# A change to a kernel

A Trainium2 kernel in Tile for eight cores. Each change is traced through the code before it is run; then its result is given, and at the end why.

## The inputs

From the reference program:

~~~python
kernel_name = 'mk_prb_d1_jaxref_r8_4b669b'
~~~

The reference program's inputs, by name, type and shape, before any split over the cores:

~~~text
L0_attn_x: bfloat16 [16, 512, 128]
L0_attn_W_qkv: bfloat16 [128, 3072]
L0_attn_b_qkv: bfloat16 [3072]
L0_attn_W_out: bfloat16 [1024, 128]
L0_attn_b_out: bfloat16 [128]
L0_ffn_wqkv: bfloat16 [2, 128, 1536]
L0_ffn_q_scale: bfloat16 [2, 64]
L0_ffn_k_scale: bfloat16 [2, 64]
L0_ffn_wo: bfloat16 [2, 512, 128]
L0_ffn_ln_g: bfloat16 [2, 128]
L0_ffn_ln_b: bfloat16 [2, 128]
L0_ffn_w1: bfloat16 [2, 128, 682]
L0_ffn_b1: bfloat16 [2, 682]
L0_ffn_w2: bfloat16 [2, 341, 128]
L0_ffn_b2: bfloat16 [2, 128]
~~~

## The kernel

This version passes the check below.

~~~python
import numpy as np
import ml_dtypes
import concourse.bass as bass
from concourse import mybir
BF = mybir.dt.bfloat16
F32 = mybir.dt.float32
ACT = mybir.ActivationFunctionType
ALU = mybir.AluOpType
def input_shard_spec():
    return {"L0_attn_x": (("core_a", "core_b", "hbm"), None, None)}
def _tables():
    D, n, win = 64, 512, 64
    half = np.arange(0, D, 2, dtype=np.float64)
    inv = 1.0 / 10000.0 ** (half / D)
    t = np.arange(n, dtype=np.float64)
    fr = t[:, None] * inv[None, :]
    fr = np.concatenate([fr, fr], -1)
    base = (half + 0.4 * D) / (1.4 * D)
    sc = base[None, :] ** ((t - n // 2) / float(win // 2))[:, None]
    sc = np.concatenate([sc, sc], -1)
    sign = np.where(np.arange(D) < D // 2, -1.0, 1.0)[None, :]
    cos, sin = np.cos(fr), np.sin(fr) * sign
    tabs = [cos * sc, sin * sc, cos / sc, sin / sc]
    out = np.stack([np.concatenate([a.T, a.T], 0) for a in tabs], 1)
    return np.ascontiguousarray(out.astype(np.float32)).astype(ml_dtypes.bfloat16)
def _consts():
    ident = np.eye(128)
    cent = np.eye(128) - 1.0 / 128
    mean = np.full((128, 128), 1.0 / 128)
    sel = np.zeros((128, 4, 128))
    for hp in range(4):
        sel[:64, hp, 2 * hp] = 1
        sel[64:, hp, 2 * hp + 1] = 1
    lm = np.zeros((128, 8, 64))
    p, q = np.arange(128)[:, None], np.arange(64)[None, :]
    bad = np.where(p < 64, q > p, q < p - 64)
    lm[:] = np.where(bad, -30000.0, 0.0)[:, None, :]
    lm[:64, 0, :] = -30000.0
    out = np.concatenate([ident, cent, mean, sel.reshape(128, 512), lm.reshape(128, 512)], 1)
    return np.ascontiguousarray(out.astype(np.float32)).astype(ml_dtypes.bfloat16)
def kernel(tc, ins, outs):
    nc = tc.nc
    V, A, G, P, S = nc.vector, nc.scalar, nc.gpsimd, nc.tensor, nc.sync
    x_d = ins["L0_attn_x"]
    out_d = outs[0]
    tab_d = nc.inline_tensor(_tables(), name="rot_tables")
    con_d = nc.inline_tensor(_consts(), name="consts")
    from contextlib import ExitStack
    with ExitStack() as es:
        es.enter_context(nc.allow_non_contiguous_dma("layouts"))
        es.enter_context(nc.allow_low_precision("bf16"))
        cp = es.enter_context(tc.tile_pool(name="const", bufs=1))
        wk = es.enter_context(tc.tile_pool(name="work", bufs=2))
        ps = es.enter_context(tc.tile_pool(name="psum", bufs=1, space=bass.MemoryType.PSUM))
        dp = es.enter_context(tc.tile_pool(name="dram", bufs=1, space=bass.MemoryType.DRAM))
        def ct(shape, name, dt=BF):
            return cp.tile(shape, dt, name=name)
        x_sb = ct([128, 8, 128], "x_sb")
        con = ct([128, 11 * 128], "con")
        ident, cent, meanm = con[:, 0:128], con[:, 128:256], con[:, 256:384]
        sel = con[:, 384:896].rearrange("p (h m) -> p h m", h=4)
        lmask = con[:, 896:1408]
        wf = [ct([128, 1536], f"wqkv{l}") for l in range(2)]
        wqkv = ct([128, 3072], "wqkv_m")
        scr = ct([4, 4, 32], "scr")
        tab = wk.tile([128, 4, 512], BF, name="tab", tag="oT", bufs=2)
        vrow = ct([23, 128], "vrow")
        b1r = ct([2, 682], "b1r")
        wo = [ct([128, 4, 128], f"wo{l}") for l in range(2)]
        w1 = [ct([128, 682], f"w1_{l}") for l in range(2)]
        FB = [(0, 114), (114, 114), (228, 113)]
        w2 = [ct([114, 3, 128], f"w2_{l}") for l in range(2)]
        wout = ct([128, 8, 128], "wout")
        def load_x(b):
            S.dma_start(out=x_sb[:, 4 * b:4 * b + 4, :], in_=x_d[b, :, :].rearrange("(p k) c -> p k c", k=4))
        def load_ffn(l):
            S.dma_start(out=wo[l][:], in_=ins["L0_ffn_wo"][l, :, :].rearrange("(h p) c -> p h c", p=128))
            S.dma_start(out=w1[l][:], in_=ins["L0_ffn_w1"][l, :, :])
            S.dma_start(out=w2[l][:, 0:2, :], in_=ins["L0_ffn_w2"][l, 0:228, :].rearrange("(j p) c -> p j c", p=114))
            S.dma_start(out=w2[l][0:113, 2, :], in_=ins["L0_ffn_w2"][l, 228:341, :])
        G.dma_start(out=vrow[0:8, :], in_=ins["L0_attn_b_qkv"][0:1024].rearrange("(h p) -> h p", p=128))
        G.dma_start(out=vrow[8:16, :], in_=ins["L0_attn_b_qkv"][2048:3072].rearrange("(h p) -> h p", p=128))
        G.dma_start(out=vrow[16:17, :], in_=ins["L0_attn_b_out"][:].rearrange("(o p) -> o p", o=1))
        G.dma_start(out=vrow[17:19, :], in_=ins["L0_ffn_ln_g"][:, :])
        G.dma_start(out=vrow[19:21, :], in_=ins["L0_ffn_ln_b"][:, :])
        G.dma_start(out=vrow[21:23, :], in_=ins["L0_ffn_b2"][:, :])
        load_x(0)
        S.dma_start(out=con[:, 0:128], in_=con_d[:, 0:128])
        load_x(1)
        S.dma_start(out=scr[0:2, 0:2, :], in_=ins["L0_ffn_q_scale"][:, :].rearrange("l (t d) -> l t d", t=2))
        S.dma_start(out=scr[2:4, 0:2, :], in_=ins["L0_ffn_k_scale"][:, :].rearrange("l (t d) -> l t d", t=2))
        S.dma_start(out=wf[0][:], in_=ins["L0_ffn_wqkv"][0, :, :])
        S.dma_start(out=tab[:], in_=tab_d[:, :, :])
        S.dma_start(out=wqkv[:, 0:2048], in_=ins["L0_attn_W_qkv"][:, 0:2048])
        S.dma_start(out=wqkv[:, 2048:], in_=ins["L0_attn_W_qkv"][:, 2048:])
        S.dma_start(out=con[:, 128:], in_=con_d[:, 128:])
        load_ffn(0)
        S.dma_start(out=b1r[:], in_=ins["L0_ffn_b1"][:, :])
        S.dma_start(out=wf[1][:], in_=ins["L0_ffn_wqkv"][1, :, :])
        S.dma_start(out=wout[:], in_=ins["L0_attn_W_out"][:, :].rearrange("(h p) c -> p h c", p=128))
        load_ffn(1)
        eps = ct([128, 1], "eps", F32)
        V.memset(eps[:], 1e-5)
        def prep_scales():
            rep = ct([4, 2, 2, 2, 32], "screp")
            for hf in range(2):
                V.tensor_copy(out=rep[:, 0, hf, :, :], in_=scr[:, 0:2, :])
                V.tensor_copy(out=rep[:, 1, hf, 0, :], in_=scr[:, 1, :])
                V.tensor_copy(out=rep[:, 1, hf, 1, :], in_=scr[:, 0, :])
            sp_ = ps.tile([128, 2, 4], F32, name="scp", tag="m", bufs=4)
            for q in range(2):
                P.matmul(sp_[:, q, :], rep[:, q, :, :, :].rearrange("p h t d -> p (h t d)"), ident[0:4, 0:4],
                         start=True, stop=True)
            V.tensor_copy(out=scf[:], in_=sp_[:])
            prep_tab(0)
        scf = ct([128, 2, 4], "scf", F32)
        def prep_tab(l):
            t = ct([128, 4, 512], f"ltab{l}")
            for i in range(4):
                col = 2 * (i // 2) + l
                V.tensor_scalar(out=t[:, i, :], in0=tab[:, i, :], scalar1=scf[:, i % 2, col:col + 1], scalar2=None, op0=ALU.mult)
            ltab.append(t)
        ltab = []
        wrot = []
        def prep_wrot(l, eng):
            wr = ct([128, 1024], f"wrot{l}")
            sv = wf[l][:, 0:1024].rearrange("p (h t d) -> p h t d", t=2, d=32)
            dv = wr[:, :].rearrange("p (h t d) -> p h t d", t=2, d=32)
            eng.tensor_copy(out=dv[:, :, 0, :], in_=sv[:, :, 1, :])
            eng.tensor_copy(out=dv[:, :, 1, :], in_=sv[:, :, 0, :])
            wrot.append(wr)
        fvec = ct([128, 23], "fvec", F32)
        vecb = ct([128, 23], "vecb")
        obias = ct([128, 1], "obias", F32)
        b1f = [ct([114, 6], f"b1f{l}", F32) for l in range(2)]
        def prep_vecs():
            vp = ps.tile([128, 24], BF, name="vecp", tag="m", bufs=4)
            P.transpose(vp[:, 0:23], vrow[:, :], ident[0:23, 0:23])
            V.tensor_copy(out=fvec[:, :], in_=vp[:, 0:23])
            V.tensor_copy(out=vecb[:], in_=vp[:, 0:23])
        def prep_mlp(l):
            bp1 = ps.tile([114, 6, 2], F32, name="b1p", tag="m", bufs=4)
            for j, (o, n) in enumerate(FB):
                for g in range(2):
                    c = slice(g * 341 + o, g * 341 + o + n)
                    P.matmul(bp1[0:n, 2 * j + g, 0:1], w1[l][:, c], vecb[:, 19 + l:20 + l], start=True, stop=False)
                    P.matmul(bp1[0:n, 2 * j + g, 0:1], b1r[:, c], ident[0:2, l:l + 1], start=False, stop=True)
            V.tensor_copy(out=b1f[l][:, 0:4], in_=bp1[:, 0:4, 0])
            V.tensor_copy(out=b1f[l][0:113, 4:6], in_=bp1[0:113, 4:6, 0])
            V.tensor_scalar(out=w1[l][:], in0=w1[l][:], scalar1=fvec[:, 17 + l:18 + l], scalar2=None, op0=ALU.mult)
        def prep_out():
            bp = ps.tile([128, 1], F32, name="bp", tag="m", bufs=4)
            for hp in range(8):
                P.matmul(bp[:], wout[:, hp, :], vecb[:, 8 + hp:9 + hp], start=(hp == 0), stop=(hp == 7))
            V.tensor_scalar(out=obias[:], in0=bp[:], scalar1=fvec[:, 16:17], scalar2=fvec[:, 22:23], op0=ALU.add, op1=ALU.add)
        xnT = ct([128, 2, 512], "xnT")
        xT = [xnT, ct([128, 2, 512], "xT1", F32)]
        hT = ct([128, 2, 516], "hT")
        st = ct([128, 8, 6], "st", F32)
        mv = ct([128, 8, 2], "mv", F32)
        rs = ct([128, 8], "rs", F32)
        xn = wk.tile([128, 8, 128], BF, name="xn", tag="otm", bufs=2)
        A.preload_act_table_set("natural_log_exp_and_others")
        G.memset(hT[64:128, :, 0:1], 0.0)
        for b in range(2):
            sl = slice(4 * b, 4 * b + 4)
            for k in range(4 * b, 4 * b + 4):
                V.bn_stats(out=st[:, k, :], in_=x_sb[:, k, :])
                V.bn_aggr(out=mv[:, k, :], in_=st[:, k, :])
            A.activation(out=rs[:, sl], in_=mv[:, sl, 1], func=ACT.Ln, bias=eps[:])
            A.activation(out=rs[:, sl], in_=rs[:, sl], func=ACT.Exp, scale=-0.5)
            tp = ps.tile([128, 512], BF, name="tp", tag=f"f{b}", bufs=2)
            for k in range(4 * b, 4 * b + 4):
                V.tensor_scalar(out=xn[:, k, :], in0=x_sb[:, k, :], scalar1=mv[:, k, 0:1], scalar2=rs[:, k:k + 1],
                                op0=ALU.subtract, op1=ALU.mult)
                P.transpose(tp[:, (k % 4) * 128:(k % 4 + 1) * 128], xn[:, k, :], ident)
            tv = tp[:].rearrange("c (k p) -> c p k", k=4)
            V.tensor_copy(out=hT[0:64, b, 0:512].rearrange("c (p k) -> c p k", k=4), in_=tv[0:64])
            V.tensor_copy(out=hT[64:128, b, 1:513].rearrange("c (p k) -> c p k", k=4), in_=tv[64:128])
            A.copy(out=xnT[:, b, :].rearrange("c (p k) -> c p k", k=4), in_=tv)
        prep_scales()
        prep_wrot(0, G)
        prep_vecs()
        va_l = [ct([128, 4, 8, 65], f"va_l{b}") for b in range(2)]
        va_m = [ct([128, 4, 8, 65], f"va_m{i}") for i in range(2)]
        for t in va_l + va_m:
            G.memset(t[:, :, :, 64:65], 1.0)
        va_s = [ct([128, 4, 520], f"va_s{b}") for b in range(2)]
        for t in va_s:
            G.memset(t[0:64, 0, :], 0.0)
        qk = [[ct([128, 576], f"qk{b}_{j}") for j in range(8)] for b in range(2)]
        for b in range(2):
            for j in range(4, 8):
                G.memset(qk[b][j][:, 0:64], 0.0)
        rdr = [[[dp.tile([8, 512], BF, name=f"rdr{l}{b}{g}") for g in range(2)] for b in range(2)] for l in range(2)]
        cnt = [0]
        cur = [0]
        def f_tile(shape, name, dt=F32):
            return ps.tile(shape, dt, name=name, tag=f"f{cur[0]}", bufs=2)
        def m_tile(shape, name, dt=F32):
            return ps.tile(shape, dt, name=name, tag="m", bufs=4)
        def s_tile(name):
            return ps.tile([128, 512], F32, name=name, tag="m", bufs=4)
        nosync = mybir.DependencyInfo(mybir.DependencyClass.NoSync, mybir.DependencyReason.DATA)
        fence = {"since": [], "last": None}
        def actx(*a, **k):
            ins = A.activation(*a, **k).ins
            if fence["last"] is not None:
                tc.add_manual_dep(ins, fence["last"], nosync, reason="act table order")
            fence["since"].append(ins.name)
            return ins
        def gelu_begin():
            fence["block"] = []
        def gelu(**k):
            ins = A.activation(func=ACT.Gelu, **k).ins
            for nm in (fence["since"] if not fence["block"] else fence["block"][-1:]):
                tc.add_manual_dep(ins, nm, nosync, reason="act table order")
            fence["block"].append(ins.name)
        def gelu_end():
            pre = A.preload_act_table_set("natural_log_exp_and_others").ins
            tc.add_manual_dep(pre, fence["block"][-1], nosync, reason="act table order")
            fence["last"] = pre.name
            fence["since"] = []
        hT1 = ct([128, 2, 512], "hT1")
        G.memset(hT1[64:128, :, 0:1], 0.0)
        fin = []
        mine = [ct([128, 512], f"mine{b}") for b in range(2)]
        every = [dp.tile([128, 8, 512], BF, name="every0"), ct([128, 8, 512], "every1")]
        FBN = FB
        def ffn_attn(l, b, hin, xin):
            def rot_tile(j):
                pa = f_tile([128, 512], "pa")
                P.matmul(pa[:], wf[l][:, j * 128:(j + 1) * 128], hin[:, b, 0:512], start=True, stop=True)
                pb = f_tile([128, 512], "pb")
                P.matmul(pb[:], wrot[l][:, j * 128:(j + 1) * 128], hin[:, b, 0:512], start=True, stop=True)
                sq = wk.tile([128, 512], BF, name=f"sq{b}", bufs=5)
                actx(out=sq[:], in_=pa[:], func=ACT.Square)
                ti = 0 if j < 4 else 2
                t1 = wk.tile([128, 512], BF, name="t1", bufs=3)
                t2 = wk.tile([128, 512], BF, name="t2", bufs=3)
                V.tensor_tensor(out=t1[:], in0=pa[:], in1=ltab[l][:, ti, :], op=ALU.mult)
                V.tensor_tensor(out=t2[:], in0=pb[:], in1=ltab[l][:, ti + 1, :], op=ALU.mult)
                t3 = qk[b][j][:, 0:512] if j < 4 else qk[b][j][:, 64:576]
                G.tensor_tensor(out=t3, in0=t1[:], in1=t2[:], op=ALU.add)
                return sq, t3
            def norm_chain(g, sqs):
                ss = f_tile([128, 512], "ss")
                for i in range(4):
                    P.matmul(ss[:], sel[:, i, :], sqs[i][:], start=(i == 0), stop=(i == 3))
                ssc = wk.tile([8, 512], F32, name="ssc", bufs=1)
                V.tensor_scalar(out=ssc[:], in0=ss[0:8, :], scalar1=1e-24, scalar2=None, op0=ALU.max)
                actx(out=ssc[:], in_=ssc[:], func=ACT.Ln)
                rr = wk.tile([8, 512], BF, name="rr", bufs=2)
                actx(out=rr[:], in_=ssc[:], func=ACT.Exp, scale=-0.5)
                dr = rdr[l][b][g]
                S.dma_start(out=dr[:, :], in_=rr[:])
                rb = wk.tile([128, 4, 512], BF, name="rb", bufs=2)
                for hf in range(2):
                    src = dr[:, :].rearrange("(j t) n -> t j n", t=2)[hf:hf + 1, :, :]
                    S.dma_start(out=rb[hf * 64:(hf + 1) * 64, :, :], in_=src.to_broadcast([64, 4, 512]))
                return rb
            def apply_norm(rb, trs):
                for i in range(4):
                    V.tensor_tensor(out=trs[i], in0=trs[i], in1=rb[:, i, :], op=ALU.mult)
            def scores(hp):
                pt = wk.tile([128, 2, 512], BF, name="ptl", tag=f"ptl{b}", bufs=2)
                sp = [f_tile([128, 512], f"sl{i}") for i in range(2)]
                for i in range(2):
                    P.matmul(sp[i][:], ident, lmask, start=True, stop=False)
                for w in range(8):
                    for i in range(2):
                        pr = slice(i * 64, (i + 1) * 64)
                        P.matmul(sp[i][:, w * 64:(w + 1) * 64], qk[b][4 + hp][pr, w * 64:w * 64 + 128],
                                 qk[b][hp][pr, w * 64:(w + 1) * 64], start=False, stop=(w == 7))
                for i in range(2):
                    actx(out=pt[:, i, :], in_=sp[i][:], func=ACT.Exp, scale=8.0)
                return pt[:].rearrange("p i (w q) -> p i w q", q=64)
            def values(hp, pv):
                for i in range(2):
                    h = 2 * hp + i
                    op = f_tile([128, 4, 65], "opl")
                    for m in range(4):
                        vv = va_s[b][:, m, h * 65:(h + 1) * 65]
                        P.matmul(op[0:64, m, :], pv[:, i, 2 * m, :], vv, start=True, stop=True)
                        P.matmul(op[64:128, m, :], pv[:, i, 2 * m + 1, :], va_l[b][:, m, h, :], start=True, stop=True)
                    rl = wk.tile([128, 4], F32, name="rl", bufs=4)
                    V.reciprocal(out=rl[:], in_=op[:, :, 64])
                    V.tensor_tensor(out=otok[:, :, h, :], in0=op[:, :, 0:64],
                                    in1=rl[:].unsqueeze(2).to_broadcast([128, 4, 64]), op=ALU.mult)
            rbs, trs = [], []
            for g in range(2):
                sqs = []
                trs.append([])
                for j in (2 * g, 2 * g + 4, 2 * g + 1, 2 * g + 5):
                    sq, t3 = rot_tile(j)
                    sqs.append(sq)
                    trs[g].append(t3)
                    yield 1.3
                rbs.append(norm_chain(g, sqs))
                if g == 0:
                    for k in range(4):
                        vp = f_tile([128, 512], "vp")
                        P.matmul(vp[:], hin[:, b, k * 128:(k + 1) * 128], wf[l][:, 1024:1536], start=True, stop=True)
                        actx(out=va_l[b][:, k, :, 0:64], in_=vp[:].rearrange("p (h d) -> p h d", d=64), func=ACT.Copy)
                        if k % 2:
                            yield 0.8
                    vflat = va_l[b][:].rearrange("p k h d -> p k (h d)")
                    S.dma_start(out=va_s[b][0:64, 1:4, :], in_=vflat[64:128, 0:3, :])
                    S.dma_start(out=va_s[b][64:128, :, :], in_=vflat[0:64, :, :])
            apply_norm(rbs[0], trs[0])
            yield 1.0
            otok = wk.tile([128, 4, 8, 64], BF, name="otok", bufs=2)
            p0 = scores(0)
            yield 1.2
            p1 = scores(1)
            yield 1.2
            apply_norm(rbs[1], trs[1])
            values(0, p0)
            yield 1.2
            p2 = scores(2)
            yield 1.2
            values(1, p1)
            yield 1.0
            p3 = scores(3)
            yield 1.2
            values(2, p2)
            yield 1.0
            values(3, p3)
            yield 1.0
            oT = wk.tile([128, 4, 512], BF, name="oT", tag="oT", bufs=2)
            for qb in range(0, 4, 2):
                tp = f_tile([128, 4, 2, 128], "tpl", BF)
                for q2 in range(2):
                    for hp in range(4):
                        P.transpose(tp[:, hp, q2, :], otok[:, qb + q2, 2 * hp:2 * hp + 2, :].rearrange("p h d -> p (h d)"), ident)
                V.tensor_copy(out=oT[:, :, qb * 128:(qb + 2) * 128], in_=tp[:].rearrange("p h q t -> p h (q t)"))
            yield 1.5
            wp = f_tile([128, 512], "wp")
            for hp in range(4):
                P.matmul(wp[:], wo[l][:, hp, :], oT[:, hp, :], start=(hp == 0), stop=(hp == 3))
            x1 = wk.tile([128, 512], F32, name="x1", bufs=2)
            V.tensor_tensor(out=x1[:], in0=wp[:], in1=xin[:, b, :], op=ALU.add)
            h2 = wk.tile([128, 512], BF, name="h2", tag="h2", bufs=2)
            G.memset(h2[64:128, 0:1], 0.0)
            V.tensor_copy(out=h2[0:64, :], in_=x1[0:64, :])
            V.tensor_copy(out=h2[64:128, 1:512], in_=x1[64:128, 0:511])
            hc = f_tile([128, 512], "hc")
            P.matmul(hc[:], cent, h2[:], start=True, stop=True)
            sq2 = wk.tile([128, 512], BF, name="sq2", bufs=2)
            actx(out=sq2[:], in_=hc[:], func=ACT.Square)
            vr = f_tile([128, 512], "vr")
            P.matmul(vr[:], meanm, sq2[:], start=True, stop=True)
            lr = wk.tile([128, 512], F32, name="lr", bufs=1)
            actx(out=lr[:], in_=vr[:], func=ACT.Ln, bias=eps[:])
            actx(out=lr[:], in_=lr[:], func=ACT.Exp, scale=-0.5)
            hn = wk.tile([128, 512], BF, name="hn", bufs=2)
            V.tensor_tensor(out=hn[:], in0=hc[:], in1=lr[:], op=ALU.mult)
            state[(l, b)] = (x1, hn)
            yield 4.0
        state = {}
        def mlp_stage(l, b):
            x1, hn = state[(l, b)]
            act = wk.tile([114, 3, 512], BF, name="act", bufs=2)
            for j, (o, n) in enumerate(FB):
                gp = f_tile([128, 512], "gp")
                P.matmul(gp[0:n, :], w1[l][:, 341 + o:341 + o + n], hn[:], start=True, stop=True)
                ge = wk.tile([128, 512], BF, name="ge", bufs=3)
                gelu(out=ge[0:n, :], in_=gp[0:n, :], bias=b1f[l][0:n, 2 * j + 1:2 * j + 2])
                ap_ = f_tile([128, 512], "ap_")
                P.matmul(ap_[0:n, :], w1[l][:, o:o + n], hn[:], start=True, stop=True)
                V.scalar_tensor_tensor(out=act[0:n, j, :], in0=ap_[0:n, :], scalar=b1f[l][0:n, 2 * j:2 * j + 1],
                                       in1=ge[0:n, :], op0=ALU.add, op1=ALU.mult)
            return act
        def mlp_out(l, b, act):
            x1, hn = state[(l, b)]
            if l == 0:
                yp = f_tile([128, 512], "yp")
                for j, (o, n) in enumerate(FB):
                    P.matmul(yp[:], w2[l][0:n, j, :], act[0:n, j, :], start=(j == 0), stop=(j == 2))
                V.scalar_tensor_tensor(out=xT[1][:, b, :], in0=yp[:], scalar=fvec[:, 21:22], in1=x1[:],
                                       op0=ALU.add, op1=ALU.add)
                V.tensor_copy(out=hT1[0:64, b, :], in_=xT[1][0:64, b, :])
                G.tensor_copy(out=hT1[64:128, b, 1:512], in_=xT[1][64:128, b, 0:511])
            else:
                xb = wk.tile([128, 512], BF, name="xb", tag="h2", bufs=2)
                V.tensor_scalar(out=xb[:], in0=x1[:], scalar1=obias[:], scalar2=None, op0=ALU.add)
                fin.append((b, xb, act))
        def finish(b, xb, act):
            cur[0] = b
            yp = f_tile([128, 4, 128], "yfin")
            for k in range(4):
                P.matmul(yp[:, k, :], xb[:, k::4], ident, start=True, stop=False)
                for j, (o, n) in enumerate(FB):
                    P.matmul(yp[:, k, :], act[0:n, j, k::4], w2[1][0:n, j, :], start=False, stop=(j == 2))
            V.tensor_tensor(out=mine[b][:].rearrange("p (k c) -> p k c", k=4), in0=yp[:], in1=ypart[:, 4 * b:4 * b + 4, :], op=ALU.add)
        def lockstep(gens, skew):
            gs = [[skew * b, g, b] for b, g in enumerate(gens)]
            t = 0.0
            while gs:
                e = min(gs, key=lambda e: e[0])
                cur[0] = e[2]
                try:
                    e[0] += next(e[1])
                except StopIteration:
                    gs.remove(e)
                    continue
                nt = min([e[0] for e in gs])
                if nt > t:
                    yield nt - t
                    t = nt
        def ffn_pair(skew0, skew1):
            yield from lockstep([ffn_attn(0, b, hT, xT[0]) for b in range(2)], skew0)
            yield 2.0
            gelu_begin()
            acts = []
            for b in range(2):
                cur[0] = b
                acts.append(mlp_stage(0, b))
            gelu_end()
            for b in range(2):
                cur[0] = b
                mlp_out(0, b, acts[b])
            yield 2.0
            def last(b):
                yield from ffn_attn(1, b, hT1, xT[1])
                gelu_begin()
                act = mlp_stage(1, b)
                gelu_end()
                mlp_out(1, b, act)
                yield 4.0
            yield from lockstep([last(b) for b in range(2)], skew1)
        ypart = ct([128, 8, 128], "ypart", F32)
        SOFF = {0: 0, 1: 512, 3: 896, 2: 1024}
        def mha():
            otms = {}
            def vproj(u):
                b, hh = divmod(u, 2)
                for k in range(4):
                    vp = m_tile([128, 512], "vpm")
                    P.matmul(vp[:], xnT[:, b, k * 128:(k + 1) * 128], wqkv[:, 2048 + hh * 512:2048 + (hh + 1) * 512],
                             start=True, stop=True)
                    actx(out=va_m[u % 2][:, k, :, 0:64], in_=vp[:].rearrange("p (h d) -> p h d", d=64), func=ACT.Copy)
                    if k % 2:
                        yield 1.0
            def proj(n):
                b, hp = divmod(n, 8)
                qp = m_tile([128, 512], "qp")
                P.matmul(qp[:], wqkv[:, hp * 128:(hp + 1) * 128], xnT[:, b, :], start=True, stop=True)
                qs = wk.tile([128, 512], BF, name="qs", bufs=3)
                V.tensor_scalar(out=qs[:], in0=qp[:], scalar1=fvec[:, hp:hp + 1], scalar2=None, op0=ALU.add)
                kp = m_tile([128, 512], "kp")
                P.matmul(kp[:], wqkv[:, 1024 + hp * 128:1024 + (hp + 1) * 128], xnT[:, b, :], start=True, stop=True)
                ks = wk.tile([128, 512], BF, name="ks", bufs=3)
                actx(out=ks[:], in_=kp[:], func=ACT.Copy)
                return qs, ks
            def values(n, pt):
                u = n // 4
                if u not in otms:
                    otms[u] = wk.tile([128, 4, 8, 64], BF, name="otm", tag="otm", bufs=2)
                for i in range(2):
                    h = 2 * (n % 4) + i
                    op = m_tile([128, 4, 65], "opm")
                    for qb in range(4):
                        for kb in range(qb + 1):
                            o = SOFF[kb] + (qb - kb) * 128
                            P.matmul(op[:, qb, :], pt[:, i, o:o + 128], va_m[u % 2][:, kb, h, :], start=(kb == 0), stop=(kb == qb))
                    rl = wk.tile([128, 4], F32, name="rlm", bufs=4)
                    V.reciprocal(out=rl[:], in_=op[:, :, 64])
                    V.tensor_tensor(out=otms[u][:, :, h, :], in0=op[:, :, 0:64],
                                    in1=rl[:].unsqueeze(2).to_broadcast([128, 4, 64]), op=ALU.mult)
            def outproj(u):
                b, hh = divmod(u, 2)
                otm = otms[u]
                oT = wk.tile([128, 4, 512], BF, name="oTm", bufs=1)
                for qb in range(0, 4, 2):
                    tp = m_tile([128, 4, 2, 128], "tpm", BF)
                    for q2 in range(2):
                        for hp in range(4):
                            P.transpose(tp[:, hp, q2, :], otm[:, qb + q2, 2 * hp:2 * hp + 2, :].rearrange("p h d -> p (h d)"), ident)
                    V.tensor_copy(out=oT[:, :, qb * 128:(qb + 2) * 128], in_=tp[:].rearrange("p h q t -> p h (q t)"))
                    yield 0.9
                yp = m_tile([128, 4, 128], "ym")
                for k in range(4):
                    for hp in range(4):
                        P.matmul(yp[:, k, :], oT[:, hp, k::4], wout[:, 4 * hh + hp, :], start=(hp == 0), stop=(hp == 3))
                prev = x_sb[:, 4 * b:4 * b + 4, :] if hh == 0 else ypart[:, 4 * b:4 * b + 4, :]
                V.tensor_tensor(out=ypart[:, 4 * b:4 * b + 4, :], in0=yp[:], in1=prev, op=ALU.add)
                yield 0.5
            qk_next = proj(0)
            yield 0.8
            yield from vproj(0)
            pt_prev = None
            for n in range(16):
                qs, ks = qk_next
                pt = wk.tile([128, 2, 1280], BF, name="ptm", bufs=2)
                for u in range(3):
                    kbs = [(0, 0, 512)] if u == 0 else [(1, 0, 384), (3, 384, 128)] if u == 1 else [(2, 0, 256)]
                    w = 256 if u == 2 else 512
                    sp = [s_tile(f"sm{i}") for i in range(2)]
                    for kb, off, m in kbs:
                        for i in range(2):
                            pr = slice(i * 64, (i + 1) * 64)
                            P.matmul(sp[i][:, off:off + m], ks[pr, kb * 128:(kb + 1) * 128], qs[pr, kb * 128:512],
                                     start=True, stop=True)
                    for i in range(2):
                        actx(out=pt[:, i, u * 512:u * 512 + w], in_=sp[i][:, 0:w], func=ACT.Exp, scale=0.125)
                    for kb, off, m in kbs:
                        dv = pt[:, :, u * 512 + off:u * 512 + off + 128]
                        G.affine_select(out=dv, in_=dv, pattern=[[0, 2], [1, 128]], compare_op=ALU.is_ge,
                                        fill=0.0, base=0, channel_multiplier=-1)
                    if u == 0 and n < 15:
                        qk_next = proj(n + 1)
                    yield 1.1
                if pt_prev is not None:
                    values(n - 1, pt_prev)
                    yield 1.3
                pt_prev = pt
                if n == 0:
                    prep_tab(1)
                    prep_mlp(0)
                    prep_wrot(1, G)
                if n == 2:
                    prep_mlp(1)
                    prep_out()
                if n % 4 == 0 and n:
                    yield from outproj(n // 4 - 1)
                if n % 4 == 2 and n < 14:
                    yield from vproj(n // 4 + 1)
            values(15, pt_prev)
            yield 1.0
            yield from outproj(3)
        def weave(*gens):
            live = [[t0, g, sc, i] for i, (g, t0, sc) in enumerate(gens)]
            while live:
                e = min(live, key=lambda e: e[0])
                cur[0] = e[3]
                try:
                    e[0] += next(e[1]) * e[2]
                except StopIteration:
                    live.remove(e)
        weave((ffn_pair(4.0, 8.0), 0.0, 1.0), (mha(), 0.0, 0.76))
        for a in fin:
            finish(*a)
        with tc.collective(replica_groups=[list(range(8))], shared_outs=[e[:] for e in every], sems=2) as cc:
            for b in range(2):
                cc.remote_dma_broadcast_einops(every[b][:], mine[b][:], remote_sem=cc.sems[b], repeat="R p f -> S p R f")
            for b in range(2):
                cc.wait_inc(cc.sems[b], 16, acquire=[every[b][:]])
                for r4 in range(2):
                    S.dma_start(out=out_d[b + 8 * r4:b + 8 * r4 + 7:2, :, :].rearrange("r (p k) c -> p r (k c)", k=4),
                                in_=every[b][:, 4 * r4:4 * r4 + 4, :])
~~~

## The check

Each version is built for the chip and then run in the instruction-level simulator with its race detector on. The run must end, and the outputs must be finite and agree with the reference within bounds. A version can fail by a data race, a semaphore race, a deadlock, NaN or inf, wrong values, a read of memory that it has not written, or a refusal by the build. The simulator fills memory that was never written with NaN and refuses most reads of bytes that still belong to an earlier tile. Tile gives a tile its slot at its first write; tiles of one tag take their slots in the order in which the code first writes them, while other ready work may be reordered; a deadlock over slots is found when the kernel is built.

## Change 1, to the kernel above

~~~diff
--- before.py
+++ after.py
@@ -50,9 +50,10 @@
         es.enter_context(nc.allow_non_contiguous_dma("layouts"))
         es.enter_context(nc.allow_low_precision("bf16"))
         cp = es.enter_context(tc.tile_pool(name="const", bufs=1))
-        wk = es.enter_context(tc.tile_pool(name="work", bufs=2))
-        ps = es.enter_context(tc.tile_pool(name="psum", bufs=1, space=bass.MemoryType.PSUM))
         dp = es.enter_context(tc.tile_pool(name="dram", bufs=1, space=bass.MemoryType.DRAM))
+        inner = es.enter_context(ExitStack())
+        wk = inner.enter_context(tc.tile_pool(name="work", bufs=2))
+        ps = inner.enter_context(tc.tile_pool(name="psum", bufs=1, space=bass.MemoryType.PSUM))
         def ct(shape, name, dt=BF):
             return cp.tile(shape, dt, name=name)
         x_sb = ct([128, 8, 128], "x_sb")
@@ -224,8 +225,11 @@
         hT1 = ct([128, 2, 512], "hT1")
         G.memset(hT1[64:128, :, 0:1], 0.0)
         fin = []
-        mine = [ct([128, 512], f"mine{b}") for b in range(2)]
-        every = [dp.tile([128, 8, 512], BF, name="every0"), ct([128, 8, 512], "every1")]
+        WID = [512, 514]
+        mine = [ct([128, WID[b]], f"mine{b}") for b in range(2)]
+        every = [dp.tile([128, 8, WID[0]], BF, name="every0"), ct([128, 8, WID[1]], "every1")]
+        recip = ct([128, 256], "recip", F32)
+        exact = [False]
         FBN = FB
         def ffn_attn(l, b, hin, xin):
             def rot_tile(j):
@@ -233,7 +237,7 @@
                 P.matmul(pa[:], wf[l][:, j * 128:(j + 1) * 128], hin[:, b, 0:512], start=True, stop=True)
                 pb = f_tile([128, 512], "pb")
                 P.matmul(pb[:], wrot[l][:, j * 128:(j + 1) * 128], hin[:, b, 0:512], start=True, stop=True)
-                sq = wk.tile([128, 512], BF, name=f"sq{b}", bufs=5)
+                sq = wk.tile([128, 512], BF, name="sq", tag=f"sq{0 if exact[0] else b}", bufs=4)
                 actx(out=sq[:], in_=pa[:], func=ACT.Square)
                 ti = 0 if j < 4 else 2
                 t1 = wk.tile([128, 512], BF, name="t1", bufs=3)
@@ -262,8 +266,38 @@
             def apply_norm(rb, trs):
                 for i in range(4):
                     V.tensor_tensor(out=trs[i], in0=trs[i], in1=rb[:, i, :], op=ALU.mult)
+            def exact_scores(hp):
+                pt = wk.tile([128, 2, 512], BF, name="ptl", bufs=2)
+                for i in range(2):
+                    pr = slice(i * 64, (i + 1) * 64)
+                    for g in range(2):
+                        sp = f_tile([64, 4, 128], "sx")
+                        for w4 in range(4):
+                            w = 4 * g + w4
+                            P.matmul(sp[:, w4, :], qk[b][hp][pr, w * 64:(w + 1) * 64],
+                                     qk[b][4 + hp][pr, w * 64:w * 64 + 128], start=True, stop=True)
+                        sm = wk.tile([64, 4, 128], F32, name="smx", tag="smx", bufs=2)
+                        V.tensor_copy(out=sm[:], in_=sp[:])
+                        G.affine_select(out=sm[:], in_=sm[:], pattern=[[0, 4], [1, 128]], compare_op=ALU.is_ge,
+                                        fill=-1e30, base=0, channel_multiplier=-1)
+                        G.affine_select(out=sm[:], in_=sm[:], pattern=[[0, 4], [-1, 128]], compare_op=ALU.is_ge,
+                                        fill=-1e30, base=64, channel_multiplier=1)
+                        if g == 0:
+                            G.memset(sm[:, 0, 0:64], -1e30)
+                        mx = wk.tile([64, 4], F32, name="mxl", bufs=2)
+                        V.reduce_max(out=mx[:], in_=sm[:], axis=mybir.AxisListType.X)
+                        V.tensor_tensor(out=sm[:], in0=sm[:], in1=mx[:].unsqueeze(2).to_broadcast([64, 4, 128]), op=ALU.subtract)
+                        px = wk.tile([64, 4, 128], BF, name="pxl", tag="pxl", bufs=2)
+                        actx(out=px[:], in_=sm[:], func=ACT.Exp, scale=8.0)
+                        tp = f_tile([128, 4, 64], "tx", BF)
+                        for w4 in range(4):
+                            P.transpose(tp[:, w4, :], px[:, w4, :], ident[0:64, 0:64])
+                        V.tensor_copy(out=pt[:, i, g * 256:(g + 1) * 256].rearrange("p (w q) -> p w q", w=4), in_=tp[:])
+                return pt[:].rearrange("p i (w q) -> p i w q", q=64)
             def scores(hp):
-                pt = wk.tile([128, 2, 512], BF, name="ptl", tag=f"ptl{b}", bufs=2)
+                if exact[0]:
+                    return exact_scores(hp)
+                pt = wk.tile([128, 2, 512], BF, name="ptl", tag=f"ptl{0 if exact[0] else b}", bufs=2)
                 sp = [f_tile([128, 512], f"sl{i}") for i in range(2)]
                 for i in range(2):
                     P.matmul(sp[i][:], ident, lmask, start=True, stop=False)
@@ -283,10 +317,10 @@
                         vv = va_s[b][:, m, h * 65:(h + 1) * 65]
                         P.matmul(op[0:64, m, :], pv[:, i, 2 * m, :], vv, start=True, stop=True)
                         P.matmul(op[64:128, m, :], pv[:, i, 2 * m + 1, :], va_l[b][:, m, h, :], start=True, stop=True)
-                    rl = wk.tile([128, 4], F32, name="rl", bufs=4)
-                    V.reciprocal(out=rl[:], in_=op[:, :, 64])
+                    rl = recip[:, 32 * (2 * l + b) + 4 * h:32 * (2 * l + b) + 4 * h + 4]
+                    V.reciprocal(out=rl, in_=op[:, :, 64])
                     V.tensor_tensor(out=otok[:, :, h, :], in0=op[:, :, 0:64],
-                                    in1=rl[:].unsqueeze(2).to_broadcast([128, 4, 64]), op=ALU.mult)
+                                    in1=rl.unsqueeze(2).to_broadcast([128, 4, 64]), op=ALU.mult)
             rbs, trs = [], []
             for g in range(2):
                 sqs = []
@@ -350,7 +384,7 @@
             actx(out=sq2[:], in_=hc[:], func=ACT.Square)
             vr = f_tile([128, 512], "vr")
             P.matmul(vr[:], meanm, sq2[:], start=True, stop=True)
-            lr = wk.tile([128, 512], F32, name="lr", bufs=1)
+            lr = wk.tile([128, 512], F32, name="lr", tag="lr", bufs=1)
             actx(out=lr[:], in_=vr[:], func=ACT.Ln, bias=eps[:])
             actx(out=lr[:], in_=lr[:], func=ACT.Exp, scale=-0.5)
             hn = wk.tile([128, 512], BF, name="hn", bufs=2)
@@ -392,7 +426,7 @@
                 P.matmul(yp[:, k, :], xb[:, k::4], ident, start=True, stop=False)
                 for j, (o, n) in enumerate(FB):
                     P.matmul(yp[:, k, :], act[0:n, j, k::4], w2[1][0:n, j, :], start=False, stop=(j == 2))
-            V.tensor_tensor(out=mine[b][:].rearrange("p (k c) -> p k c", k=4), in0=yp[:], in1=ypart[:, 4 * b:4 * b + 4, :], op=ALU.add)
+            V.tensor_tensor(out=mine[b][:, 0:512].rearrange("p (k c) -> p k c", k=4), in0=yp[:], in1=ypart[:, 4 * b:4 * b + 4, :], op=ALU.add)
         def lockstep(gens, skew):
             gs = [[skew * b, g, b] for b, g in enumerate(gens)]
             t = 0.0
@@ -464,10 +498,10 @@
                         for kb in range(qb + 1):
                             o = SOFF[kb] + (qb - kb) * 128
                             P.matmul(op[:, qb, :], pt[:, i, o:o + 128], va_m[u % 2][:, kb, h, :], start=(kb == 0), stop=(kb == qb))
-                    rl = wk.tile([128, 4], F32, name="rlm", bufs=4)
-                    V.reciprocal(out=rl[:], in_=op[:, :, 64])
+                    rl = recip[:, 128 + 8 * n + 4 * i:128 + 8 * n + 4 * i + 4]
+                    V.reciprocal(out=rl, in_=op[:, :, 64])
                     V.tensor_tensor(out=otms[u][:, :, h, :], in0=op[:, :, 0:64],
-                                    in1=rl[:].unsqueeze(2).to_broadcast([128, 4, 64]), op=ALU.mult)
+                                    in1=rl.unsqueeze(2).to_broadcast([128, 4, 64]), op=ALU.mult)
             def outproj(u):
                 b, hh = divmod(u, 2)
                 otm = otms[u]
@@ -486,6 +520,28 @@
                 prev = x_sb[:, 4 * b:4 * b + 4, :] if hh == 0 else ypart[:, 4 * b:4 * b + 4, :]
                 V.tensor_tensor(out=ypart[:, 4 * b:4 * b + 4, :], in0=yp[:], in1=prev, op=ALU.add)
                 yield 0.5
+            def exact_probs(qs, ks, pt):
+                for i in range(2):
+                    pr = slice(i * 64, (i + 1) * 64)
+                    for qb in range(4):
+                        w = (qb + 1) * 128
+                        sp = s_tile("sxm")
+                        P.matmul(sp[:, 0:w], qs[pr, qb * 128:w], ks[pr, 0:w], start=True, stop=True)
+                        sm = wk.tile([128, 512], F32, name="smm", tag="smx", bufs=2)
+                        V.tensor_copy(out=sm[:, 0:w], in_=sp[:, 0:w])
+                        G.affine_select(out=sm[:, qb * 128:w], in_=sm[:, qb * 128:w], pattern=[[-1, 128]],
+                                        compare_op=ALU.is_ge, fill=-1e30, base=0, channel_multiplier=1)
+                        mx = wk.tile([128, 1], F32, name="mxm", bufs=2)
+                        V.reduce_max(out=mx[:], in_=sm[:, 0:w], axis=mybir.AxisListType.X)
+                        V.tensor_scalar(out=sm[:, 0:w], in0=sm[:, 0:w], scalar1=mx[:], scalar2=None, op0=ALU.subtract)
+                        px = wk.tile([128, 512], BF, name="pxm", tag="pxl", bufs=2)
+                        actx(out=px[:, 0:w], in_=sm[:, 0:w], func=ACT.Exp, scale=0.125)
+                        tp = m_tile([128, 4, 128], "txm", BF)
+                        for kb in range(qb + 1):
+                            P.transpose(tp[:, kb, :], px[:, kb * 128:(kb + 1) * 128], ident)
+                        for kb in range(qb + 1):
+                            o = SOFF[kb] + (qb - kb) * 128
+                            V.tensor_copy(out=pt[:, i, o:o + 128], in_=tp[:, kb, :])
             qk_next = proj(0)
             yield 0.8
             yield from vproj(0)
@@ -493,7 +549,11 @@
             for n in range(16):
                 qs, ks = qk_next
                 pt = wk.tile([128, 2, 1280], BF, name="ptm", bufs=2)
-                for u in range(3):
+                if exact[0]:
+                    exact_probs(qs, ks, pt)
+                    if n < 15:
+                        qk_next = proj(n + 1)
+                for u in range(0 if exact[0] else 3):
                     kbs = [(0, 0, 512)] if u == 0 else [(1, 0, 384), (3, 384, 128)] if u == 1 else [(2, 0, 256)]
                     w = 256 if u == 2 else 512
                     sp = [s_tile(f"sm{i}") for i in range(2)]
@@ -539,13 +599,44 @@
                 except StopIteration:
                     live.remove(e)
         weave((ffn_pair(4.0, 8.0), 0.0, 1.0), (mha(), 0.0, 0.76))
+        ok = wk.tile([128, 256], F32, name="ok", tag="lr", bufs=1)
+        okc = ct([128, 1], "okc", F32)
+        badb = ct([128, 1], "badb")
+        V.tensor_scalar(out=ok[:], in0=recip[:], scalar1=1e-30, scalar2=None, op0=ALU.is_ge)
+        V.scalar_tensor_tensor(out=ok[:], in0=recip[:], scalar=1e30, in1=ok[:], op0=ALU.is_le, op1=ALU.mult)
+        V.reduce_sum(out=okc[:], in_=ok[:], axis=mybir.AxisListType.X)
+        V.tensor_scalar(out=badb[:], in0=okc[:], scalar1=255.5, scalar2=None, op0=ALU.is_lt)
+        bsum = m_tile([128, 1], "bsum")
+        P.matmul(bsum[:], meanm, badb[:], start=True, stop=True)
+        V.tensor_copy(out=mine[1][:, 512:513], in_=bsum[:])
+        V.memset(mine[1][:, 513:514], 0.0)
         for a in fin:
             finish(*a)
-        with tc.collective(replica_groups=[list(range(8))], shared_outs=[e[:] for e in every], sems=2) as cc:
-            for b in range(2):
-                cc.remote_dma_broadcast_einops(every[b][:], mine[b][:], remote_sem=cc.sems[b], repeat="R p f -> S p R f")
-            for b in range(2):
-                cc.wait_inc(cc.sems[b], 16, acquire=[every[b][:]])
-                for r4 in range(2):
-                    S.dma_start(out=out_d[b + 8 * r4:b + 8 * r4 + 7:2, :, :].rearrange("r (p k) c -> p r (k c)", k=4),
-                                in_=every[b][:, 4 * r4:4 * r4 + 4, :])
+        def exchange():
+            with tc.collective(replica_groups=[list(range(8))], shared_outs=[e[:] for e in every], sems=2) as cc:
+                for b in range(2):
+                    cc.remote_dma_broadcast_einops(every[b][:], mine[b][:], remote_sem=cc.sems[b], repeat="R p f -> S p R f")
+                for b in range(2):
+                    cc.wait_inc(cc.sems[b], 16, acquire=[every[b][:]])
+                    for r4 in range(2):
+                        S.dma_start(out=out_d[b + 8 * r4:b + 8 * r4 + 7:2, :, :].rearrange("r (p k) c -> p r (k c)", k=4),
+                                    in_=every[b][:, 4 * r4:4 * r4 + 4, 0:512])
+        flag = ct([1, 1], "flag", F32)
+        flagi = ct([1, 1], "flagi", mybir.dt.int32)
+        exchange()
+        V.reduce_max(out=flag[:], in_=every[1][0:1, :, 512], axis=mybir.AxisListType.X)
+        V.tensor_scalar(out=flagi[:], in0=flag[:], scalar1=0.0, scalar2=None, op0=ALU.is_gt)
+        inner.close()
+        bad = nc.values_load(flagi[0:1, 0:1], min_val=0, max_val=1)
+        with tc.If(bad > 0):
+            with tc.tile_pool(name="work2", bufs=2) as wk, tc.tile_pool(name="psum2", bufs=1, space=bass.MemoryType.PSUM) as ps:
+                exact[0] = True
+                fence.update(since=[], last=None)
+                del fin[:]
+                for g in (mha(), ffn_pair(0.0, 1e9)):
+                    cur[0] = 1
+                    for _ in g:
+                        pass
+                for a in fin:
+                    finish(*a)
+            exchange()
~~~

### Trace

1. Hunks in order.
 - Pools: `dp` now opens before `wk` and `ps`; those two go into `inner`, closed later.
 - `WID`: `mine1` and `every1` become 514 wide. `recip` is [128,256] F32; `exact` is a Python flag.
 - `sq`: tag `sq{0 if exact[0] else b}`, bufs 5 to 4.
 - `exact_scores`: new tags `smx`, `mxl`, `pxl`, `ptl`; PSUM tiles in `f{cur}`.
 - `scores`: early return when exact. Both `values` write into `recip` instead of `rl` tiles.
 - `lr`: explicit tag. `finish`: slices `mine[b][:, 0:512]`.
 - `exact_probs`, and the `mha` loop that selects it.
 - Tail: flag computation, `exchange()`, `inner.close()`, `values_load`, `tc.If` that retraces `mha()` and `ffn_pair(0.0, 1e9)` with new pools, then a second `exchange()`.

2. Does `sq` with 4 buffers stall on the first, non-exact pass? Each half b has its own tag. Group g makes four sq tiles, and `norm_chain(g, sqs)` is traced before group g+1 calls `rot_tile`. Tile 5 waits for the group-0 `ss` matmuls, whose inputs are tiles 1 to 4, all written. The `ss` slot in `f{b}` comes after the pa/pb of tile 4 and before the pa of tile 5. No cycle here.

3. Are all 256 columns of `recip` written before `V.tensor_scalar(out=ok[:], in0=recip[:], ...)`? FFN: 32*(2l+b)+4h, with l,b in 0..1 and h in 0..7, gives 0..127. MHA: 128+8n+4i, n=0 gives 128..135, n=15, i=1 gives 252..255. `values(15, pt_prev)` covers the last. The FFN writes use op rows 0..127. All bytes are written, and each range is separate.

4. The flag arithmetic: `okc` sums 256 ones, compared with 255.5. `badb` is BF, and `meanm` averages it into `bsum`. The 513th column of `mine1` takes `bsum`, and column 513 is zeroed by memset. `every[1][0:1, :, 512]` exists in SBUF after `wait_inc(..., acquire=[every[b][:]])`. Output reads `0:512`. For ordinary inputs the flag is 0, so the If body is not executed. `ok` takes tag `lr` after the last `lr` tile has its readers traced, so its slot frees.

5. Does untaken code still matter? The body of `with tc.If(bad > 0)` is traced by Python, and its tiles need slots in the schedule. Slot deadlocks are found when the kernel is built, so the body has to be schedulable even though it is never run.

6. Which names do the closures use inside? `with ... as wk` and `as ps` rebind the variables of `kernel`, which `f_tile`, `ffn_attn` and `mha` close over. They therefore see `work2` and `psum2`. PSUM tags `f0`, `f1` (2 each) and `m` (4) make eight banks. `tab`, however, stays a tile of the closed `work` pool, with `tag="oT", bufs=2`.

7. Does the retraced `mha()` touch `tab`? The unchanged lines `if n == 0: prep_tab(1)` have no test of `exact[0]`. `prep_tab` runs `in0=tab[:, i, :]` once more, inside the If. Tag `oT` in `work` is first written as tab, oT(0,0), oT(0,1), oT(1,0), oT(1,1), on two slots. oT(0,1) needs the slot of `tab`. A tile's release depends on all of its accessors, and now one accessor is the `prep_tab(1)` in the If. That If waits on `bad`, on `flagi`, on `exchange()`, on `finish`, on the layer-1 FFN, on layer 0 b=1, on oT(0,1). This closes a circle: oT(0,1) waits for the release of `tab`, and that release waits for oT(0,1).

8. Could the closing of the pool cut that edge by releasing `tab` early? The printed lines do not show how `inner.close()` treats a later access; a builder check against it would give another refusal. A second place, not depending on this, is worth tracing.

9. `sq` in exact mode: tag `sq0` for both halves, bufs 4. `ffn_pair(0.0, 1e9)` passes skew0 = 0.0 to `lockstep`, so `gs` starts as [0,g0,0], [0,g1,1]. `min` picks b=0, adding 1.3; then b=1 at 0, adding 1.3; then b=0, and so on. The sq order is b0,b1,b0,b1,b0,b1,b0,b1: eight tiles before either `norm_chain(0, sqs)`, on four slots.

10. Tile 5 is b0's third. It needs a slot held by one of tiles 1 to 4; tile 1's reader is the `ss` matmul i=0 of b0. Could that matmul be pulled earlier? `ss` is tag `f0`, bufs 2, first written after b0's third and fourth pa and pb. The third pa is read by `actx(out=sq[:], in_=pa[:], ...)`, that is, by tile 5's write. So the third pa's slot does not free until tile 5 is written. The fourth pa needs the third pa's slot, and `ss` comes after the fourth pa. Cycle: sq tile 5, release of tile 1, `ss`, fourth pa, release of third pa, sq tile 5. Reordering other ready work does not help, since all edges are slot order within one tag or data.

11. Rest of the exact body, briefly. `ct(..., "ltab1")` and `"wrot1"` make second tiles under bufs=1 names while `ltab[1]` and `wrot[1]` still name the old ones, read later by `ffn_attn(1, ...)`. `prep_mlp(l)` would also scale `w1` twice. The second scaling of `w1` only harms values if the branch is taken.

12. Operand legality: `affine_select` and `memset` on `sm` are on SBUF, after `V.tensor_copy` from PSUM. Transposes write BF PSUM tiles. The space growth on the first pass is small: `recip` 1 KiB, 2 KiB saved from `sq`. No earlier refusal stands out; the `values_load` engine details are not shown.

13. Weighing: the cycle of step 10 is certain on every schedule once the branch is built, and step 7 is a second one on the main path. Both are met at build time, before any value is computed. The alternative is a builder check refusing the use of `tab` after its pool closed. The forecast is a slot deadlock found by the build.

Verdict before the run: it deadlocks (chance of passing: 4 in 100).

### Result

The version deadlocked.

~~~text
concourse.bass_interp.DeadlockException: Deadlock detected!
Core 0, ins I-3106, BassTilePoolBoundary (release boundary of pool work) from kernel.py::629 deadlocked waiting for instruction I-3303, InstTensorScalarPtr from kernel.py::122 to complete in instruction I-3106
Core 0, ins I-3106, BassTilePoolBoundary (release boundary of pool work) from kernel.py::629 deadlocked waiting for instruction I-3304, InstTensorScalarPtr from kernel.py::122 to complete in instruction I-3106
Core 0, ins I-3121, BassTileConditionalBlock from kernel.py::631 deadlocked waiting for instruction I-3106, BassTilePoolBoundary (release boundary of pool work) from kernel.py::629 to complete in instruction I-3121
Core 0, ins I-9071, BassTilePoolBoundary (release boundary of pool dram) from kernel.py::49 deadlocked waiting for instruction I-9065, InstRemoteWaitInc from kernel.py::620 to complete in instruction I-9071
Core 0, ins I-9071, BassTilePoolBoundary (release boundary of pool dram) from kernel.py::49 deadlocked waiting for instruction I-8461, InstDMACopy from kernel.py::264 to complete in instruction I-9071
Core 0, ins I-9071, BassTilePoolBoundary (release boundary of pool dram) from kernel.py::49 deadlocked waiting for instruction I-7769, InstDMACopy from kernel.py::264 to complete in instruction I-9071
Core 0, ins I-9071, BassTilePoolBoun
~~~

## Trying a fix

Step 7's late `prep_tab(1)` read of `tab` is the fault: boundary I-3106 of pool `work` waits for I-3303 and I-3304 (line 122), inside If I-3121, which waits for I-3106. Guard preparation during replay; steps 9, 10 and 11 justify that and serial halves. The message is cut.

~~~diff
--- before.py
+++ after.py
@@ -576,9 +576,9 @@
                     yield 1.3
                 pt_prev = pt
-                if n == 0:
+                if n == 0 and not exact[0]:
                     prep_tab(1)
                     prep_mlp(0)
                     prep_wrot(1, G)
-                if n == 2:
+                if n == 2 and not exact[0]:
                     prep_mlp(1)
                     prep_out()
@@ -634,5 +634,5 @@
                 fence.update(since=[], last=None)
                 del fin[:]
-                for g in (mha(), ffn_pair(0.0, 1e9)):
+                for g in (mha(), ffn_pair(1e9, 1e9)):
                     cur[0] = 1
                     for _ in g:
~~~

With the guards, the If reads no tile of `work`, and it keeps the prepared `ltab`, `wrot`, `w1` and `obias`. Skew 1e9 traces half 0 whole before half 1, so the four `sq0` and two `ptl` slots drain in order. The pools `work2` and `psum2` need no more space than the first ones. The remaining risk is the second `exchange()` inside the If, which the first deadlock may have hidden. Chance of passing: 82 in 100.

The patched version passed the check.

The first message names the late read of `tab` as the blocking access, and the run agrees: with that read gone from the arm, and with the other changes of the patch, no fault stops the build. The patched version was not run on a chip. By step 4 the flag is 0 on ordinary inputs, so the pass most likely shows only that the exact arm builds; it does not test the values that the arm computes. The patch cures the fault, since the replay reuses the prepared tables and no longer reads `tab`. It gives up the layer-0 overlap of the two halves in the exact pass only. The guard on `n == 2` and the skew 1e9 were never tested alone, so neither is proven necessary for the build. For the values the guard on `n == 2` is needed by the code: without it a taken arm would scale `w1[1]` a second time.

## Why change 1 failed

The deciding rule comes from the message: a pool's boundary also waits for accesses to its tiles that are traced after `inner.close()`, even in an arm that would not be taken, while that arm waits for the boundary. Before the change `prep_tab(1)` ran once and `work` closed only at the end of the kernel, after every use of `tab`.

On a chip. The build stops while the instructions are being ordered, so no program exists and nothing reaches a chip.

The trace in hindsight. The outcome was forecast rightly, but the reported wait is on a pool's boundary, not the slot deadlock of step 13. Step 7 found the decisive read of `tab` inside the If, yet "This closes a circle: oT(0,1) waits for the release of `tab`" is likely false. Its premise "oT(0,1) needs the slot of `tab`" does not hold, since the tag has two slots and oT(0,1) could take the one that oT(0,0) frees. Step 8 left open how the closed pool treats a later access, and the message settles it.

Steps 9 and 10 count rightly eight `sq` tiles on four slots before either `norm_chain`. Step 10's "The fourth pa needs the third pa's slot" is false: it could take the third pb's freed slot, which moves the stall to the fourth pb. The printed part of the message does not name that cycle, and no run had the guards without skew 1e9, so step 13's "certain on every schedule" is untested. The patched version runs b=0 through first and lacks it. Step 11's second scaling of `w1` is also gone there.

To carry over. When a pool is closed early, list every tile of that pool which code traced after the close still accesses, such as functions retraced in a later `tc.If`, including one-time preparation calls. For a retrace, also recount shared tag slots for the order in which it interleaves.
